# A change to a kernel

A Trainium2 kernel in raw Bass. Each change is traced through the code before it is run; then its result is given, and at the end why.

## The inputs

From the reference program:

~~~python
kernel_name = 'mk_gnn_resnorm_d1_gnn_r8_cb563f'
_drawn_inputs = setup_inputs
def setup_inputs(seed: int=0):
    np.random.seed(seed)
    _w = jnp.asarray
    def _rec_inputs():
        import jax
        import jax.numpy as jnp
        _gk = jax.random.key(seed)
        x = -0.0008691 + 1 * jax.random.normal(jax.random.fold_in(_gk, 1), (12500, 128), jnp.float32)
        _s = jax.random.randint(jax.random.fold_in(_gk, 2), (100000,), 0, 12500, jnp.int32)
        _d = jax.random.randint(jax.random.fold_in(_gk, 3), (100000,), 0, 12500, jnp.int32)
        _loop = jnp.arange(12500, dtype=jnp.int32)
        src = jnp.concatenate([_s, _d, _loop])
        dst = jnp.concatenate([_d, _s, _loop])
        _o = jnp.argsort(dst, stable=True)
        src = src[_o]
        dst = dst[_o]
        return (x, src, dst)
    x, src, dst = _rec_inputs()
    def _L0_gnn_setup():
        import jax, jax.numpy as jnp
        import numpy as np
        N_NODES = 1250
        N_EDGES = 80000
        D_IN = 128
        D_OUT = 128
        key = jax.random.key(seed)
        ks = jax.random.split(key, 8)
        x = jax.random.normal(ks[0], (N_NODES, D_IN), dtype=jnp.float32)
        edge_index = jax.random.randint(ks[1], (2, N_EDGES), 0, N_NODES, dtype=jnp.int64)
        batch = jnp.zeros((N_NODES,), dtype=jnp.int64)
        s_in = 1.0 / np.sqrt(D_IN)
        s_out = 1.0 / np.sqrt(D_OUT)
        W_lin = jax.random.uniform(ks[2], (D_OUT, D_IN), jnp.float32, -s_in, s_in)
        b_lin = jax.random.uniform(ks[3], (D_OUT,), jnp.float32, -s_in, s_in)
        W_gate = jax.random.uniform(ks[4], (1, D_IN), jnp.float32, -s_in, s_in)
        b_gate = jax.random.uniform(ks[5], (1,), jnp.float32, -s_in, s_in)
        W_out = jax.random.uniform(ks[6], (D_OUT, D_OUT), jnp.float32, -s_out, s_out)
        b_out = jax.random.uniform(ks[7], (D_OUT,), jnp.float32, -s_out, s_out)
        return {'x': x, 'edge_index': edge_index, 'batch': batch, 'W_lin': W_lin, 'b_lin': b_lin, 'W_gate': W_gate, 'b_gate': b_gate, 'W_out': W_out, 'b_out': b_out}
    _L0_gnn_all = _L0_gnn_setup()
    _L0_gnn_in = {k: v for k, v in _L0_gnn_all.items() if k in ('W_lin', 'b_lin', 'W_gate', 'b_gate', 'W_out', 'b_out')}
    del _L0_gnn_all
    return {'x': x, 'src': src, 'dst': dst, 'L0_gnn_W_lin': _L0_gnn_in['W_lin'], 'L0_gnn_b_lin': _L0_gnn_in['b_lin'], 'L0_gnn_W_gate': _L0_gnn_in['W_gate'], 'L0_gnn_b_gate': _L0_gnn_in['b_gate'], 'L0_gnn_W_out': _L0_gnn_in['W_out'], 'L0_gnn_b_out': _L0_gnn_in['b_out']}
def setup_inputs(seed=0):
    import zlib
    import numpy as np
    out = dict(_drawn_inputs(seed))
    spreads = {}
    factors = {}
    for name, (base, spread) in spreads.items():
        noise = np.random.default_rng([zlib.crc32(name.encode()), seed]).standard_normal(out[name].shape)
        drawn = base * np.exp(spread * noise) if base else spread * noise
        out[name] = jnp.asarray(drawn.astype(out[name].dtype))
    for name, factor in factors.items():
        out[name] = (out[name] * factor).astype(out[name].dtype)
    return out
~~~

## The kernel

This version passes the check below. Parts that the changes do not touch are left out, as marked.

~~~python
import numpy as np
import concourse.bass as bass
from concourse import mybir
from contextlib import ExitStack
F32 = mybir.dt.float32
BF16 = mybir.dt.bfloat16
I32 = mybir.dt.int32
ALU = mybir.AluOpType
ACT = mybir.ActivationFunctionType
AX = mybir.AxisListType
ENGINE = mybir.EngineType
P = 128
NODES, FEAT, EDGES = 12500, 128, 212500
BLOCKS = -(-NODES // P)
LAST_ROWS = NODES - (BLOCKS - 1) * P
DST_BITS, PLACE_BITS = 14, 8
BLOCK_SHIFT = DST_BITS + PLACE_BITS
KEY_BASE = 0x40000000
PAD_PLACE = 255
DST_MASK, PLACE_MASK = (1 << DST_BITS) - 1, (1 << PLACE_BITS) - 1
LAST_KEY = KEY_BASE | (BLOCKS - 1) << BLOCK_SHIFT | PAD_PLACE << DST_BITS
LOG_COLS, LOG_ROWS = 8, 7
BIG = 7
LOG_BIG = LOG_COLS + LOG_ROWS
LOG_KEYS = LOG_BIG + 3
BCOLS = 1 << LOG_COLS
COLS = BIG * BCOLS
KEYS = P * COLS
HALF = COLS // 2
BANK = 512
PARTS = [(0, 4), (4, 7)]
LAG = 2
MAIN_COLS = 1656
REST_ROWS, REST_COLS = 14, 38
PAD_AT = MAIN_COLS + REST_COLS
TAIL_ROWS = 16
LO, HI, HCOLS = 16, 7, 4
EDGE_COLS = 1696
HGROUPS = EDGE_COLS // HCOLS
T = 40
CHUNKS = 44
TILES = (EDGES + BLOCKS * (P - 1)) // P
BATCH = 4
NB = T // BATCH
EARLY = T // 2
WIDTH = FEAT + 1
ROW = FEAT + 2
NODE_ROWS, NODE_COLS = 125, 100
GATE_COLS = 10
NEG = -1.0e30
GB = 7
GROUPS = BLOCKS // GB
def check_shapes():
    assert P * MAIN_COLS + REST_ROWS * REST_COLS == EDGES and NODE_ROWS * NODE_COLS == NODES
    assert EARLY % BATCH == 0 and CHUNKS % 4 == 0 and (CHUNKS - 1) * T + EARLY < TILES <= CHUNKS * T and (CHUNKS + 1) * T * P < KEYS + TAIL_ROWS * P
    assert PAD_AT + BLOCKS <= COLS and PAD_AT <= EDGE_COLS <= COLS and PARTS[1][0] * BCOLS <= MAIN_COLS and HALF >= GB * FEAT and GB == 7
    assert LO * HI >= BLOCKS and BLOCKS % GB == 0 and GROUPS % 2 == 0
def as_float(bits):
    return float(np.array([bits], np.uint32).view(np.float32)[0])
def graph_attention(nc, x, src, dst, w_lin, b_lin, w_gate, b_gate, w_out, b_out, out):
    check_shapes()
    with ExitStack() as ctx:
        def sb(name, shape, dt=F32):
            return ctx.enter_context(nc.sbuf_tensor(name, shape, dt))
        def sem(name):
            return ctx.enter_context(nc.semaphore(name))
        table = nc.dram_tensor("node_table", (NODES, ROW), F32).ap()
        skeys = nc.dram_tensor("sorted_keys", (1 + KEYS + TAIL_ROWS * P,), I32).ap()
        rows_a, rows_b = sb("rows_a", [P, COLS]), sb("rows_b", [P, COLS])
        turn_a, turn_b = sb("turn_a", [P, COLS]), sb("turn_b", [P, COLS])
# ... lines 71 to 73 left out
        nodes_sb = sb("nodes_sb", [P, 13000])
# ... lines 75 to 129 left out
        weights = [sb(f"weights{k}", [P, 2, T]) for k in range(2)]
        spread = sb("spread", [P, 2 * BATCH, P])
        def again(buf, k, width):
            return buf[:, k * HALF:k * HALF + GB * width].rearrange("p (c f) -> p c f", f=width)
        x_grp, y_grp, pooled = ([again(buf, k, FEAT) for k in range(2)] for buf in (rows_a, rows_b, turn_a))
        resid = [again(turn_b, k, FEAT) for k in range(2)]
        pooled_t = [arena[:, k * HALF:k * HALF + GB * P].rearrange("p (c f) -> p c f", f=P) for k in range(2)]
        free_at = 2 * T * ROW
        inv_den = arena[:, free_at:free_at + BLOCKS]
        ratio = arena[:, free_at + BLOCKS:free_at + 2 * BLOCKS]
        share = arena[:, free_at + 2 * BLOCKS:free_at + 8 * BLOCKS].rearrange("p (b k) -> p b k", k=6)
        share_t = [sb(f"share_t{k}", [6 * GB, P], BF16) for k in range(2)]
        bias_at_i, bias_at = (arena[0:2, free_at + (8 + k * 9) * BLOCKS:free_at + (17 + k * 9) * BLOCKS].bitcast(dt)
# ... lines 143 to 148 left out
        mean_var = [sb(f"mean_var{k}", [P, GB, 2]) for k in range(2)]
        std, inv_std, shift = ([sb(f"{name}{k}", [P, GB]) for k in range(2)] for name in ("std", "inv_std", "shift"))
        bank = [ctx.enter_context(nc.psum_tensor(f"bank{k}", [P, 512], F32)) for k in range(8)]
        hist_ps = bank[7][0:LO * HCOLS, 0:HI * HCOLS].rearrange("p (h k) -> p h k", k=HCOLS)
# ... lines 153 to 158 left out
        def tile_ps(slot):
            return bank[slot // 2][:, (slot % 2) * 256:(slot % 2) * 256 + WIDTH]
        src_loaded, dst_loaded, x_loaded, weights_loaded = sem("src_loaded"), sem("dst_loaded"), sem("x_loaded"), sem("weights_loaded")
        iotas_ready, consts_ready = sem("iotas_ready"), sem("consts_ready")
        prod_ready, prod_used, gates_ready, ones_ready = sem("prod_ready"), sem("prod_used"), sem("gates_ready"), sem("ones_ready")
        table_stored, keys_stored, zero_ready = sem("table_stored"), sem("keys_stored"), sem("zero_ready")
        onehots_ready, hist_ready, spread_ready, counts_ready = sem("onehots_ready"), sem("hist_ready"), sem("spread_ready"), sem("counts_ready")
        wo_turned, wo_copied, wc_ready, wc_copied = sem("wo_turned"), sem("wo_copied"), sem("wc_ready"), sem("wc_copied")
        bias_iota_ready, bias_split, bias_spread, bias_copied = sem("bias_iota_ready"), sem("bias_split"), sem("bias_spread"), sem("bias_copied")
        steps_done, turned, turn_copied = ([sem(f"{name}{g}") for g in range(2)] for name in ("steps_done", "turned", "turn_copied"))
        part_stored = [sem(f"part_stored{g}") for g in range(2)]
        blank_ready, sums_blank = sem("blank_ready"), sem("sums_blank")
        k3_loaded = [sem(f"k3_loaded{k}") for k in range(2)]
        k3_used = sem("k3_used")
        prep_done, prep_turned, prep_copied = sem("prep_done"), sem("prep_turned"), sem("prep_copied")
        rows_gathered = [sem(f"rows_gathered{k}") for k in range(2)]
        gather_buf_free, late_gathered = sem("gather_buf_free"), sem("late_gathered")
        gates_turned, run_max_done, tile_max_turned, carry_done, carry_turned = (
            sem("gates_turned"), sem("run_max_done"), sem("tile_max_turned"), sem("carry_done"), sem("carry_turned"))
        expo_done, expo_turned, weights_ready = sem("expo_done"), sem("expo_turned"), sem("weights_ready")
        spread_done, tiles_summed, sums_added = sem("spread_done"), sem("tiles_summed"), sem("sums_added")
        x_in = [sem(f"x_in{k}") for k in range(2)]
        dens_ready, pooled_ready, pooled_turned, pooled_copied, y_ready, y_used = (
            sem("dens_ready"), sem("pooled_ready"), sem("pooled_turned"), sem("pooled_copied"), sem("y_ready"), sem("y_used"))
        var_ready, std_ready, norm_ready, out_ready = sem("var_ready"), sem("std_ready"), sem("norm_ready"), sem("out_ready")
        normalised = sem("normalised")
        stored = [sem(f"stored{k}") for k in range(2)]
        to_cols, to_rows = {}, {}
        steps = LOG_COLS * (LOG_COLS - 1) // 2
        for k in range(LOG_COLS, LOG_KEYS + 1):
            steps += 1 + max(0, k - LOG_BIG)
            to_cols[k] = steps
            steps += min(k - LOG_COLS, LOG_ROWS)
            to_rows[k] = steps
            steps += LOG_COLS
        all_steps = steps
        turning = [(k, back, g, at[k]) for k in range(LOG_COLS + 1, LOG_KEYS + 1) for back, at in enumerate((to_cols, to_rows)) for g in range(2)]
        def cols_of(g):
            return slice(PARTS[g][0] * BCOLS, PARTS[g][1] * BCOLS)
        def banks_of(k, back, g):
            lo, hi = PARTS[g][0] * BCOLS, PARTS[g][1] * BCOLS
            for n in range(2):
                at = lo + n * BANK
                yield bank[4 * back + 2 * g + n], at, min(BANK, hi - at), 4 * (k - LOG_COLS - 1) + 2 * back + n + 1
        def loop(engine, start, end):
            return nc.Fori(start, end, engines=[engine], hint_back_edge=True)
        block = ctx.enter_context(nc.Block())
        def group_of(a, g, parts):
            if parts == "whole":
                return a[bass.ds(g * GB * P, GB * P), :].rearrange("(c p) f -> p c f", p=P)
            if parts == "full":
                return a[g * GB * P:g * GB * P + (GB - 1) * P, :].rearrange("(c p) f -> p c f", p=P)
            return a[NODES - LAST_ROWS:NODES, :]
        @block.sync
        def _(sp):
# ... lines 214 to 226 left out
            def store_keys(g):
                sp.wait_ge(steps_done[g], all_steps)
                lo, hi = PARTS[g]
                sp.dma_start(skeys[1 + lo * P * BCOLS:1 + hi * P * BCOLS].rearrange("(b p c) -> p b c", p=P, c=BCOLS),
                             rows_a.ap().bitcast(I32)[:, cols_of(g)].rearrange("p (b c) -> p b c", c=BCOLS)).then_inc(part_stored[g], 16)
            def load_chunk(i, par):
                for shift in range(3):
                    sp.dma_start(k3[par][:, shift, :],
                                 skeys[bass.ds(i * (T * P) + shift, T * P)].rearrange("(t n) -> t n", n=P)).then_inc(k3_loaded[par], 16)
            store_keys(0)
            sp.wait_ge(keys_stored, 32)
            sp.wait_ge(part_stored[0], 16)
            load_chunk(0, 0)
            store_keys(1)
            sp.wait_ge(part_stored[1], 16)
            with sp.Fori(0, CHUNKS // 2 - 1) as j:
                sp.wait_ge(k3_used, 2 * j + 1)
                load_chunk(2 * j + 1, 1)
                sp.wait_ge(k3_used, 2 * j + 2)
                load_chunk(2 * j + 2, 0)
            sp.wait_ge(k3_used, CHUNKS - 1)
            load_chunk(CHUNKS - 1, 1)
            def load_x(g, par, last=False):
                if last:
                    sp.dma_start(x_grp[par][:, 0:GB - 1, :], group_of(x, g, "full")).then_inc(x_in[par], 16)
                    sp.dma_start(x_grp[par][0:LAST_ROWS, GB - 1, :], group_of(x, g, "rest")).then_inc(x_in[par], 16)
                else:
                    sp.dma_start(x_grp[par][:, :, :], group_of(x, g, "whole")).then_inc(x_in[par], 16)
            def store(g, par, last=False):
                sp.wait_ge(out_ready, g + 1)
                if last:
                    sp.dma_start(group_of(out, g, "full"), y_grp[par][:, 0:GB - 1, :]).then_inc(stored[par], 16)
                    sp.dma_start(group_of(out, g, "rest"), y_grp[par][0:LAST_ROWS, GB - 1, :]).then_inc(stored[par], 16)
                else:
                    sp.dma_start(group_of(out, g, "whole"), y_grp[par][:, :, :]).then_inc(stored[par], 16)
            def step(g, par, last=False):
                sp.wait_ge(y_used, g + 3)
                load_x(g + 2, par, last)
                store(g, par)
            load_x(0, 0)
            load_x(1, 1)
            with sp.Fori(0, GROUPS // 2 - 2) as j:
                step(2 * j, 0)
                step(2 * j + 1, 1)
            step(GROUPS - 4, 0)
            step(GROUPS - 3, 1, last=True)
            store(GROUPS - 2, 0)
            store(GROUPS - 1, 1, last=True)
            sp.wait_ge(stored[0], 16 * (GROUPS // 2))
            sp.wait_ge(stored[1], 16 * (GROUPS // 2 + 1))
            sp.wait_ge(table_stored, 16)
        @block.gpsimd
        def _(pool):
            pool.iota(iota_i[:, :], [[1, P]], base=0, channel_multiplier=0)
            pool.iota(part_idx_i[:, :], [[1, 1]], base=0, channel_multiplier=1)
            pool.iota(padkey_i[:, :], [[1, BLOCKS]], base=0, channel_multiplier=0)
            pool.iota(diag_i[:, :, :], [[-1, HCOLS], [-HCOLS, LO]], base=0, channel_multiplier=1)
            pool.drain().then_inc(iotas_ready, 1)
            pool.wait_ge(x_loaded, 16)
            pool.wait_ge(weights_loaded, 16 * 6)
            pool.memset(node_rows[:, :, FEAT:FEAT + 1], 1.0).then_inc(ones_ready, 1)
            for c in range(NODE_COLS // GATE_COLS):
                if c > 0:
                    pool.wait_ge(prod_used, c)
                pool.tensor_tensor(gate_prod[0:NODE_ROWS], node_rows[:, c * GATE_COLS:(c + 1) * GATE_COLS, 0:FEAT],
                                   wg[0:NODE_ROWS].unsqueeze(1).to_broadcast([NODE_ROWS, GATE_COLS, FEAT]),
                                   ALU.mult).then_inc(prod_ready, 1)
            pool.wait_ge(table_stored, 16)
            pool.memset(sums, 0.0).then_inc(sums_blank, 1)
            pool.wait_ge(hist_ready, 1)
            pool.iota(bias_at_i[:, :, :, :], [[-6, GB], [-1, 3], [1, 6 * GB]], base=0, channel_multiplier=-3)
            pool.drain().then_inc(bias_iota_ready, 1)
            def gather(par, tiles, gathered):
                for t in tiles:
                    pool.indirect_dma_start(out=gathered_rows[par][:, t, :], out_offset=None, in_=table[:, :],
                                            in_offset=bass.IndirectOffsetOnAxis(ap=gather_at[par][:, t:t + 1], axis=0)
                                            ).then_inc(gathered, 16)
            def gather_chunks(j, last=False):
                for c in range(4):
                    par = c % 2
                    pool.wait_ge(prep_copied, 4 * j + (c + 1))
                    pool.wait_ge(gather_buf_free, 4 * j + (c + 1))
                    pool.nop(nofuse=True)
                    early = EARLY if last and c == 3 else T
                    gather(par, range(early), rows_gathered[par])
                    gather(par, range(early, TILES - (CHUNKS - 1) * T if last and c == 3 else T), late_gathered)
            with loop(ENGINE.Pool, 0, CHUNKS // 4 - 1) as j:
                gather_chunks(j)
            gather_chunks(CHUNKS // 4 - 1, last=True)
            def pool_group(g, par):
                if not (isinstance(g, int) and g < 2):
                    pool.wait_ge(pooled_turned, g - 1)
                here = sums[:, bass.ds(g * GB * WIDTH, GB * WIDTH)].rearrange("p (c w) -> p c w", w=WIDTH)
                pool.tensor_tensor(pooled[par][:, :, :], here[:, :, 0:FEAT],
                                   inv_den[:, bass.ds(g * GB, GB)].unsqueeze(2).to_broadcast([P, GB, FEAT]),
                                   ALU.mult).then_inc(pooled_ready, 1)
            pool.wait_ge(dens_ready, 1)
            pool_group(0, 0)
            pool_group(1, 1)
            with loop(ENGINE.Pool, 1, GROUPS // 2) as j:
                pool_group(2 * j, 0)
                pool_group(2 * j + 1, 1)
        @block.scalar
        def _(act):
            act.dma_start(wg[:, :], w_gate.partition_broadcast(P)).then_inc(weights_loaded, 16)
            act.dma_start(bg[:, :], b_gate.rearrange("(a n) -> a n", a=1).partition_broadcast(P)).then_inc(weights_loaded, 16)
            act.dma_start(wl_sb[:, :], w_lin).then_inc(weights_loaded, 16)
            act.dma_start(wo_sb[:, :], w_out).then_inc(weights_loaded, 16)
            act.dma_start(bl_col[:, :], b_lin.rearrange("(n a) -> n a", a=1)).then_inc(weights_loaded, 16)
            act.dma_start(bias2[1:2, :], b_out.rearrange("(a n) -> a n", a=1)).then_inc(weights_loaded, 16)
            act.wait_ge(wo_turned, 1)
            act.activation(wo_t[:, :], bank[4][:, 0:P], ACT.Copy).then_inc(wo_copied, 1)
            act.wait_ge(wc_ready, 1)
            act.activation(wc_t[:, :], bank[5][:, 0:P], ACT.Copy)
            act.activation(bias2[0:1, :], bank[5][0:1, P:2 * P], ACT.Copy).then_inc(wc_copied, 1)
            act.wait_ge(weights_loaded, 16 * 6)
            for c in range(NODE_COLS // GATE_COLS):
                act.wait_ge(prod_ready, c + 1)
                for n in range(GATE_COLS):
                    at = c * GATE_COLS + n
# ... lines 347 to 357 left out
            def copy_prep(i, par):
                act.wait_ge(prep_turned, i + 1)
                act.activation(gather_at[par][:, :], prep_ps[:, 0, :], ACT.Copy)
                act.activation(place_t[par][:, :], prep_ps[:, 1, :], ACT.Copy)
                act.activation(offs[par][:, :], tile_block_ps, ACT.Copy)
                act.activation(tile_pen[par][:, :], tile_pen_ps, ACT.Copy)
                act.drain().then_inc(prep_copied, 1)
            def weigh(i, par, tiles=slice(0, T)):
                act.wait_ge(expo_turned, i + 1)
                act.activation(weights[par][:, :, tiles], expo_ps[:, :, tiles], ACT.Exp).then_inc(weights_ready, 1)
# ... lines 368 to 371 left out
            last.then_inc(bias_copied, 1)
            with loop(ENGINE.Activation, 0, CHUNKS // 2 - 1) as j:
                for par in range(2):
                    copy_prep(2 * j + (par + 1), 1 - par)
                    weigh(2 * j + par, par)
            copy_prep(CHUNKS - 1, 1)
            weigh(CHUNKS - 2, 0)
            weigh(CHUNKS - 1, 1, slice(0, EARLY))
            weigh(CHUNKS, 1, slice(EARLY, T))
            def copy_pooled(g, par):
                act.wait_ge(pooled_turned, g + 1)
                for c, n in ((0, 4), (4, GB - 4)):
                    act.activation(pooled_t[par][:, c:c + n, :], bank[2 * par + c // 4][:, 0:n * P].rearrange("p (c f) -> p c f", f=P), ACT.Copy)
                act.activation(share_t[par][:, :], bank[2 * par + 1][0:6 * GB, 3 * P:], ACT.Copy)
                act.drain().then_inc(pooled_copied, 1)
            def take_root(g, par):
                act.wait_ge(var_ready, g + 1)
                act.activation(std[par][:, :], mean_var[par][:, :, 1], ACT.Sqrt, bias=eps_col[:, 0:1]).then_inc(std_ready, 1)
            def normalise(g, par, stores):
                act.wait_ge(norm_ready, g + 1)
                if stores is not None:
                    act.wait_ge(stored[par], stores)
                for c in range(GB):
                    last = act.activation(y_grp[par][:, c, :], resid[par][:, c, :], ACT.Identity,
                                          scale=inv_std[par][:, c:c + 1], bias=shift[par][:, c:c + 1])
                    if c in (3, GB - 1):
                        last.then_inc(normalised, 1)
                act.drain().then_inc(out_ready, 1)
            act.activation(std[0][:, 0:1], eps_col[:, :], ACT.Sqrt)
            copy_pooled(0, 0)
            copy_pooled(1, 1)
            def step(g, par, stores, more=True):
                take_root(g, par)
                if more:
                    copy_pooled(g + 2, par)
                normalise(g, par, stores)
            step(0, 0, None)
            step(1, 1, None)
            with loop(ENGINE.Activation, 1, GROUPS // 2 - 1) as j:
                step(2 * j, 0, 16 * j)
                step(2 * j + 1, 1, 16 * j)
            step(GROUPS - 2, 0, 16 * (GROUPS // 2 - 1), more=False)
            step(GROUPS - 1, 1, 16 * (GROUPS // 2 - 1), more=False)
        @block.tensor
        def _(pe):
            pe.wait_ge(weights_loaded, 16 * 6)
            pe.wait_ge(consts_ready, 1)
            pe.nop(nofuse=True)
            pe.transpose(bank[4][:, 0:P], wo_sb[:, :], ident[:, :]).then_inc(wo_turned, 1)
            pe.wait_ge(wo_copied, 1)
            pe.matmul(bank[5][:, 0:P], lhsT=wl_sb[:, :], rhs=wo_t[:, :], start=True, stop=True)
            pe.matmul(bank[5][0:1, P:2 * P], lhsT=bl_col[:, :], rhs=wo_t[:, :], start=True, stop=True).then_inc(wc_ready, 1)
            pe.wait_ge(onehots_ready, 1)
            for g in range(HGROUPS):
# ... lines 426 to 430 left out
            pe.matmul(count_ps, lhsT=ones[0:LO * HCOLS, :], rhs=hist_spread[:, :, :].rearrange("p h l -> p (h l)"),
                      start=True, stop=True).then_inc(counts_ready, 1)
            for k, back, g, steps in turning:
                if back:
# ... lines 435 to 443 left out
            def turn_prep(i):
                pe.wait_ge(prep_done, i + 1)
                if not (isinstance(i, int) and i == 0):
                    pe.wait_ge(prep_copied, i)
                pe.nop(nofuse=True)
                pe.transpose(prep_ps[:, 0, :], dst_f[:, :], ident[0:T, 0:T])
                pe.transpose(prep_ps[:, 1, :], place_f[:, :], ident[0:T, 0:T])
                pe.transpose(tile_block_ps, sums_at[:, :], ident[0:T, 0:T])
            def turn_pen(i, par):
                pe.transpose(tile_pen_ps, pen_tile[par][:, P - 1:P], ident[0:T, 0:T]).then_inc(prep_turned, 1)
# ... lines 454 to 462 left out
            def turn_softmax(i, par, n=T):
                pe.nop(nofuse=True)
                pe.transpose(gate_rows[0:n], gathered_rows[par][:, 0:n, FEAT + 1], ident[:, :]).then_inc(gates_turned, 1)
                pe.wait_ge(run_max_done, i + 1)
                pe.nop(nofuse=True)
                pe.transpose(tile_max_ps[:, 0:n], run_max[0:n, P - 1:P], ident[0:n, 0:n]).then_inc(tile_max_turned, 1)
                pe.wait_ge(carry_done, i + 1)
                pe.nop(nofuse=True)
                pe.transpose(carry_ps[0:n], carry[0:1, 0:n], ident[0:1, 0:1]).then_inc(carry_turned, 1)
                pe.wait_ge(expo_done, i + 1)
                pe.nop(nofuse=True)
                pe.transpose(expo_ps[:, 0, 0:n], expo[0:n, 0, :], ident[0:n, 0:n])
                pe.transpose(expo_ps[:, 1, 0:n], expo[0:n, 1, :], ident[0:n, 0:n]).then_inc(expo_turned, 1)
            def sum_tiles(i, par, batches):
                for b in batches:
                    pe.wait_ge(spread_done, i * NB + (b + 1))
                    pe.wait_ge(sums_added, i * T + (b + 1) * BATCH)
                    for u in range(BATCH):
                        slot = (b % 2) * BATCH + u
                        last = pe.matmul(tile_ps(slot), lhsT=spread[:, slot, :],
                                         rhs=gathered_rows[par][:, b * BATCH + u, 0:WIDTH], start=True, stop=True)
                    last.then_inc(tiles_summed, 1)
            with loop(ENGINE.PE, 0, CHUNKS // 2 - 1) as j:
                for par in range(2):
                    i = 2 * j + par
# ... lines 488 to 492 left out
                    pe.drain().then_inc(gather_buf_free, 1)
            turn_prep(CHUNKS - 1)
            turn_pen(CHUNKS - 1, 1)
            pe.wait_ge(rows_gathered[0], 16 * T * (CHUNKS // 2))
            turn_softmax(CHUNKS - 2, 0)
            sum_tiles(CHUNKS - 2, 0, range(NB))
            pe.wait_ge(rows_gathered[1], 16 * T * (CHUNKS // 2 - 1) + 16 * EARLY)
            turn_softmax(CHUNKS - 1, 1, EARLY)
            sum_tiles(CHUNKS - 1, 1, range(EARLY // BATCH))
            pe.wait_ge(late_gathered, 16 * (TILES - (CHUNKS - 1) * T - EARLY))
            turn_softmax(CHUNKS, 1)
            sum_tiles(CHUNKS - 1, 1, range(EARLY // BATCH, NB))
            def turn_pooled(g, par):
                pe.wait_ge(pooled_ready, g + 1)
                if g >= 2:
                    pe.wait_ge(pooled_copied, g - 1)
                for c in range(GB):
                    pe.transpose(bank[2 * par + c // 4][:, (c % 4) * P:(c % 4 + 1) * P], pooled[par][:, c, :], ident[:, :])
                pe.transpose(bank[2 * par + 1][0:6 * GB, 3 * P:], share[:, g * GB:(g + 1) * GB, :].rearrange("p c k -> p (c k)"),
                             ident[:, :]).then_inc(pooled_turned, 1)
            def project(g, par):
                pe.wait_ge(pooled_copied, g + 1)
                pe.wait_ge(y_used, g + 1)
                for c in range(GB):
                    to = bank[4 + 2 * par + c // 4][:, (c % 4) * P:(c % 4 + 1) * P]
                    pe.matmul(to, lhsT=pooled_t[par][:, c, :], rhs=wc_t[:, :], start=True, stop=False)
                    last = pe.matmul(to, lhsT=share_t[par][:, :], rhs=bias_of[:, c, :], start=False, stop=True)
                last.then_inc(y_ready, 1)
            turn_pooled(0, 0)
            turn_pooled(1, 1)
            for g in range(GROUPS):
                project(g, g % 2)
                if g + 2 < GROUPS:
                    turn_pooled(g + 2, g % 2)
        @block.vector
        def _(dve):
            dve.memset(zero_key[:, :], 0).then_inc(zero_ready, 1)
# ... lines 530 to 538 left out
            dve.tensor_copy(part_idx[:, :], part_idx_i[:, :])
            dve.tensor_scalar(diag_eq[:, :, :], diag_i[:, :, :], 0.0, None, ALU.is_equal)
            dve.tensor_scalar(padkey_i[:, :], padkey_i[:, :], BLOCK_SHIFT, KEY_BASE | PAD_PLACE << DST_BITS,
                              ALU.logical_shift_left, ALU.bitwise_or)
            dve.memset(bit_i[:, 0:1], 1)
            dve.drain()
            dve.tensor_scalar(ident[:, :], iota_row[:, :], part_idx[:, 0:1], None, ALU.is_equal)
            dve.tensor_reduce(same_col[:, :], diag_eq[:, :, :], AX.X, ALU.add)
            dve.tensor_reduce(is_lo[:, :], diag_eq[:, :, :].rearrange("p k l -> p l k"), AX.X, ALU.add)
            for k in range(LOG_ROWS):
                dve.tensor_scalar(bit_i[:, k + 1:k + 2], part_idx_i[:, :], k, 1, ALU.logical_shift_right, ALU.bitwise_and)
            dve.drain()
            dve.tensor_scalar(signs[:, :], bit_i[:, :], 2.0, -1.0, ALU.mult, ALU.add)
            dve.drain().then_inc(consts_ready, 1)
            dve.tensor_tensor(flips[:, :], signs[:, 1:], signs[:, 0:LOG_ROWS], ALU.mult)
            e = slice(0, P), slice(0, EDGE_COLS)
            dve.wait_ge(src_loaded, 32)
# ... lines 556 to 565 left out
            dve.tensor_scalar(part_i[e], src_i[e], 7, LO - 1, ALU.logical_shift_right, ALU.bitwise_and)
            dve.tensor_scalar(part2_i, src_i[e], 11, None, ALU.logical_shift_right)
            dve.drain()
            lo_b, hi_b = (lohi_b[:, k * EDGE_COLS:(k + 1) * EDGE_COLS].rearrange("p (g k) -> p g k", k=HCOLS) for k in range(2))
# ... lines 570 to 602 left out
            def after_last(g):
                if done[g]:
                    dve.wait_ge(steps_done[g], done[g])
            def step_ends(g, ins):
                ins.then_inc(steps_done[g], 1)
                done[g] += 1
            def exchange_mirrored(g, a, b, k):
                va, vb = (v[:, cols_of(g)].rearrange("p (a t j) -> p a t j", t=2, j=1 << (k - 1)) for v in (a, b))
                after_last(g)
                dve.tensor_tensor(vb[:, :, 0, :], va[:, :, 0, :], va[:, :, 1, ::-1], ALU.min)
                step_ends(g, dve.tensor_tensor(vb[:, :, 1, :], va[:, :, 0, ::-1], va[:, :, 1, :], ALU.max))
            def exchange(g, a, b, s):
                va, vb = (v[:, cols_of(g)].rearrange("p (a t j) -> p a t j", t=2, j=1 << s) for v in (a, b))
                after_last(g)
                dve.tensor_tensor(vb[:, :, 0, :], va[:, :, 0, :], va[:, :, 1, :], ALU.min)
                step_ends(g, dve.tensor_tensor(vb[:, :, 1, :], va[:, :, 0, :], va[:, :, 1, :], ALU.max))
            def exchange_big(g, a, b, s):
                va, vb = (v[:, :].rearrange("p (b c) -> p b c", c=BCOLS) for v in (a, b))
                after_last(g)
                blocks = range(*PARTS[g])
                for n in blocks:
                    mate = n + (1 << s)
                    if not n >> s & 1 and mate < BIG:
                        dve.tensor_tensor(vb[:, n, :], va[:, n, :], va[:, mate, :], ALU.min)
                        ins = dve.tensor_tensor(vb[:, mate, :], va[:, n, :], va[:, mate, :], ALU.max)
                    elif not n >> s & 1:
                        ins = dve.tensor_copy(vb[:, n, :], va[:, n, :])
                step_ends(g, ins)
            def sign_of(k, n):
                return 1 if k == LOG_KEYS or n >> (k - LOG_BIG) & 1 else -1
# ... lines 633 to 647 left out
            def short_phases(g):
                n = 0
                for k in range(1, LOG_COLS):
                    for s in reversed(range(k)):
                        if s == k - 1:
                            exchange_mirrored(g, rows[n % 2], rows[1 - n % 2], k)
                        else:
                            exchange(g, rows[n % 2], rows[1 - n % 2], s)
                        n += 1
                assert n % 2 == 0
# ... lines 658 to 673 left out
            def by_turns(steps, lag):
                for n in range(len(steps) + lag):
                    if n < len(steps):
                        sort_step(0, *steps[n])
                    if n >= lag:
                        sort_step(1, *steps[n - lag])
# ... lines 680 to 686 left out
            dve.tensor_tensor(hist_spread[:, :, :], hist_sum[:, :].unsqueeze(2).to_broadcast([q, HI, LO]),
                              is_lo[:, :].unsqueeze(1).to_broadcast([q, HI, LO]), ALU.mult).then_inc(spread_ready, 1)
            dve.wait_ge(counts_ready, 1)
            dve.tensor_scalar(padn_i[:, :], count_ps[:, 0:BLOCKS], -1.0, None, ALU.mult)
# ... lines 691 to 698 left out
            def kinds(k, lengths):
                return [(k, kind, n) for kind, length in lengths for n in range(length)]
            def in_rows(k):
                return kinds(k, (("rows", LOG_COLS),)) + kinds(k + 1, (("signs", 1), ("big", max(0, k + 1 - LOG_BIG))))
# ... lines 703 to 728 left out
            dve.wait_ge(sums_blank, 1)
            dve.drain().then_inc(sums_added, 2 * BATCH)
            def softmax(i, par, n=T):
                dve.wait_ge(gates_turned, i + 1)
                dve.tensor_tensor_scan(run_max[0:n, :], pen[par][0:n, 0, :], gate_rows[0:n], NEG, ALU.add, ALU.max)
                dve.drain().then_inc(run_max_done, 1)
                dve.wait_ge(tile_max_turned, i + 1)
                dve.tensor_tensor_scan(carry[0:1, 1:n + 1], tile_pen[par][:, 0:n], tile_max_ps[:, 0:n], carry[0:1, 0:1], ALU.add, ALU.max)
                dve.drain().then_inc(carry_done, 1)
                dve.wait_ge(carry_turned, i + 1)
                dve.tensor_copy(carry_col[0:n, :], carry_ps[0:n])
                if n == T:
                    dve.tensor_copy(carry[0:1, 0:1], carry[0:1, T:T + 1])
                dve.drain()
                dve.scalar_tensor_tensor(run_max2[0:n, :], pen_tile[par][0:n, :], carry_col[0:n, 0:1], run_max[0:n, :], ALU.add, ALU.max)
                dve.drain()
                dve.tensor_tensor_scan(seg_max[0:n, ::-1], pen[par][0:n, 1, ::-1], run_max2[0:n, ::-1], NEG, ALU.add, ALU.max)
                dve.drain()
                dve.tensor_tensor(expo[0:n, 0, :], gate_rows[0:n], seg_max[0:n, :], ALU.subtract)
                dve.scalar_tensor_tensor(drop[0:n, :], carry_col[0:n, :], seg_max[0:n, 0:1], goes_on[par][0:n, :], ALU.subtract, ALU.mult)
                dve.drain()
                dve.tensor_scalar(expo[0:n, 1, :], iota_row[0:n, :], prev_place[par][0:n, 0:1], drop[0:n, 0:1], ALU.is_equal, ALU.mult)
                dve.drain().then_inc(expo_done, 1)
            def spread_tile(par, t, slot):
                return dve.tensor_scalar(spread[:, slot, :], iota_row[:, :], place_t[par][:, t:t + 1],
                                         weights[par][:, 0, t:t + 1], ALU.is_equal, ALU.mult)
            def add_tile(i, par, t, slot, at_col):
                here = sums[:, bass.ds(at_col, WIDTH)]
                dve.wait_ge(sums_added, i * T + (t + 2 * BATCH))
                dve.scalar_tensor_tensor(here, here, weights[par][:, 1, t:t + 1], tile_ps(slot), ALU.mult, ALU.add).then_inc(sums_added, 1)
            dve.wait_ge(bias_iota_ready, 1)
            dve.tensor_scalar(bias_at[:, :, :, :], bias_at_i[:, :, :, :], 0.0, None, ALU.is_equal)
            dve.wait_ge(wc_copied, 1)
            left = bias2[:, :]
            for k in range(3):
                dve.tensor_copy(bias_part_b[:, :], left)
                dve.drain()
                dve.tensor_copy(bias_parts[:, k, :], bias_part_b[:, :])
                dve.drain()
                if k < 2:
                    dve.tensor_tensor(bias_left[:, k, :], left, bias_parts[:, k, :], ALU.subtract)
                    left = bias_left[:, k, :]
                    dve.drain()
            dve.drain().then_inc(bias_split, 1)
            def add_tiles(i, softmaxes, par, batches):
                dve.wait_ge(weights_ready, softmaxes)
                dve.wait_ge(prep_copied, i + 1)
                dve.nop(nofuse=True)
                at_cols = {}
                first, end = batches[0], batches[-1] + 1
                for b in range(first, end + 2):
                    if b < end and (b - first) % 2 == 0:
                        n = min(2, end - b) * BATCH
                        got = nc.values_load_multi_w_load_instructions(
                            offs[par][0:1, b * BATCH:b * BATCH + n], engines=[mybir.EngineType.DVE], min_val=0,
                            max_val=(BLOCKS - 1) * WIDTH, skip_runtime_bounds_check_because="a block times the width")[1]
                        at_cols.update({b * BATCH + k: got[k] for k in range(n)})
                    if b >= first + 2:
                        dve.wait_ge(tiles_summed, i * NB + (b - 1))
                    for u in range(BATCH):
                        slot = (b % 2) * BATCH + u
                        if b < end:
                            ins = spread_tile(par, b * BATCH + u, slot)
                            if u == BATCH - 1:
                                ins.then_inc(spread_done, 1)
                        if b >= first + 2:
                            t = (b - 2) * BATCH + u
                            add_tile(i, par, t, slot, at_cols[t])
            with loop(ENGINE.DVE, 0, CHUNKS // 2 - 1) as j:
                for par in range(2):
                    i = 2 * j + par
                    prepare(i + 1, j + par, 1 - par)
                    softmax(i, par)
                    add_tiles(i, i + 1, par, range(NB))
            prepare(CHUNKS - 1, CHUNKS // 2 - 1, 1)
            softmax(CHUNKS - 2, 0)
            add_tiles(CHUNKS - 2, CHUNKS - 1, 0, range(NB))
            softmax(CHUNKS - 1, 1, EARLY)
            add_tiles(CHUNKS - 1, CHUNKS, 1, range(EARLY // BATCH))
            softmax(CHUNKS, 1)
            add_tiles(CHUNKS - 1, CHUNKS + 1, 1, range(EARLY // BATCH, NB))
            dve.memset(share[:, :, 3:6], 1.0)
            dve.drain()
            dens = sums.rearrange("p (b w) -> p b w", w=WIDTH)[:, :, FEAT]
            dve.tensor_scalar(inv_den, dens, 1e-16, None, ALU.add)
            dve.drain()
            dve.reciprocal(inv_den, inv_den)
            dve.drain()
            dve.tensor_tensor(ratio, dens, inv_den, ALU.mult)
            dve.drain()
            dve.tensor_scalar(share[:, :, 0:3], ratio.unsqueeze(2).to_broadcast([P, BLOCKS, 3]), 0.5, None, ALU.is_gt)
            dve.drain().then_inc(dens_ready, 1)
            dve.drain().then_inc(y_used, 2)
            def add_x(g, par, x_count, peeled=None):
                dve.wait_ge(x_in[par], x_count)
                dve.wait_ge(y_ready, g + 1)
                for c, n in ((0, 4), (4, GB - 4)):
                    if peeled != "first":
                        dve.wait_ge(normalised, 2 * g - 3 + c // 4)
                    ps = bank[4 + 2 * par + c // 4][:, 0:n * P].rearrange("p (c f) -> p c f", f=P)
                    dve.tensor_tensor(resid[par][:, c:c + n, :], ps, x_grp[par][:, c:c + n, :], ALU.add)
                dve.drain().then_inc(y_used, 1)
            def measure(g, par):
                for c in range(GB):
                    dve.bn_stats(stats[:, c, :], resid[par][:, c, :])
                dve.drain()
                for c in range(GB):
                    dve.bn_aggr(mean_var[par][:, c, :], stats[:, c, :])
                dve.drain().then_inc(var_ready, 1)
            def scale_and_shift(g, par):
                dve.wait_ge(std_ready, g + 1)
                dve.reciprocal(inv_std[par][:, :], std[par][:, :])
                dve.drain()
                dve.scalar_tensor_tensor(shift[par][:, :], mean_var[par][:, :, 0], -1.0, inv_std[par][:, :], ALU.mult, ALU.mult)
                dve.drain().then_inc(norm_ready, 1)
            def step(g, par, x_count, peeled=None):
                add_x(g, par, x_count, peeled)
                if not (isinstance(g, int) and g == 0):
                    scale_and_shift(g - 1, 1 - par)
                measure(g, par)
            step(0, 0, 16, "first")
            step(1, 1, 16, "first")
            with loop(ENGINE.DVE, 1, GROUPS // 2 - 1) as j:
                step(2 * j, 0, 16 * j + 16)
                step(2 * j + 1, 1, 16 * j + 16)
            step(GROUPS - 2, 0, 16 * (GROUPS // 2))
            step(GROUPS - 1, 1, 16 * (GROUPS // 2 + 1))
            scale_and_shift(GROUPS - 1, 1)
_INS = ['x', 'src', 'dst', 'L0_gnn_W_lin', 'L0_gnn_b_lin', 'L0_gnn_W_gate', 'L0_gnn_b_gate', 'L0_gnn_W_out', 'L0_gnn_b_out']
def kernel(**inputs):
    import concourse.bacc as bacc
    from concourse.bass_utils import run_bass_kernel_spmd as run
    nc = bacc.Bacc("TRN2", target_bir_lowering=False, num_devices=1)
    arrays, args = {}, []
    for name in _INS:
        a = np.ascontiguousarray(inputs[name])
        arrays[f"in_{name}"] = a
        args.append(nc.dram_tensor(f"in_{name}", a.shape, mybir.dt.from_np(a.dtype), kind="ExternalInput").ap())
    out = nc.dram_tensor("out_0", (NODES, FEAT), F32, kind="ExternalOutput").ap()
# ... lines 868 to 871 left out
~~~

## The check

Each version is built for the chip and then run in the instruction-level simulator with its race detector on. The run must end, and the outputs must be finite and agree with the reference within bounds. A version can fail by a data race, a semaphore race, a deadlock, NaN or inf, wrong values, a read of memory that it has not written, or a refusal by the build. The simulator fills memory that was never written with NaN and refuses most reads of bytes that still belong to an earlier tile.

## Change 1, to the kernel above

~~~diff
--- before.py
+++ after.py
@@ -42,13 +42,14 @@
 TILES = (EDGES + BLOCKS * (P - 1)) // P
 BATCH = 4
 NB = T // BATCH
-EARLY = T // 2
+EARLY = 4 * BATCH
 WIDTH = FEAT + 1
 ROW = FEAT + 2
 NODE_ROWS, NODE_COLS = 125, 100
 GATE_COLS = 10
 NEG = -1.0e30
 GB = 7
+ACT_BLOCKS = 5
 GROUPS = BLOCKS // GB
 def check_shapes():
     assert P * MAIN_COLS + REST_ROWS * REST_COLS == EDGES and NODE_ROWS * NODE_COLS == NODES
@@ -181,7 +182,8 @@
         dens_ready, pooled_ready, pooled_turned, pooled_copied, y_ready, y_used = (
             sem("dens_ready"), sem("pooled_ready"), sem("pooled_turned"), sem("pooled_copied"), sem("y_ready"), sem("y_used"))
         var_ready, std_ready, norm_ready, out_ready = sem("var_ready"), sem("std_ready"), sem("norm_ready"), sem("out_ready")
-        normalised = sem("normalised")
+        rest_ready = sem("rest_ready")
+        normalised, share_ready = sem("normalised"), sem("share_ready")
         stored = [sem(f"stored{k}") for k in range(2)]
         to_cols, to_rows = {}, {}
         steps = LOG_COLS * (LOG_COLS - 1) // 2
@@ -254,6 +256,7 @@
                     sp.dma_start(x_grp[par][:, :, :], group_of(x, g, "whole")).then_inc(x_in[par], 16)
             def store(g, par, last=False):
                 sp.wait_ge(out_ready, g + 1)
+                sp.wait_ge(rest_ready, g + 1)
                 if last:
                     sp.dma_start(group_of(out, g, "full"), y_grp[par][:, 0:GB - 1, :]).then_inc(stored[par], 16)
                     sp.dma_start(group_of(out, g, "rest"), y_grp[par][0:LAST_ROWS, GB - 1, :]).then_inc(stored[par], 16)
@@ -321,11 +324,26 @@
                                    inv_den[:, bass.ds(g * GB, GB)].unsqueeze(2).to_broadcast([P, GB, FEAT]),
                                    ALU.mult).then_inc(pooled_ready, 1)
             pool.wait_ge(dens_ready, 1)
+            def normalise_rest(g, par, stores):
+                pool.wait_ge(norm_ready, g + 1)
+                if stores is not None:
+                    pool.wait_ge(stored[par], stores)
+                pool.nop(nofuse=True)
+                for c in range(ACT_BLOCKS, GB):
+                    pool.tensor_scalar(y_grp[par][:, c, :], resid[par][:, c, :], inv_std[par][:, c:c + 1], shift[par][:, c:c + 1],
+                                       ALU.mult, ALU.add)
+                pool.drain().then_inc(rest_ready, 1)
             pool_group(0, 0)
             pool_group(1, 1)
-            with loop(ENGINE.Pool, 1, GROUPS // 2) as j:
-                pool_group(2 * j, 0)
-                pool_group(2 * j + 1, 1)
+            for g in range(2):
+                pool_group(g + 2, g)
+                normalise_rest(g, g, None)
+            with loop(ENGINE.Pool, 1, GROUPS // 2 - 1) as j:
+                for par in range(2):
+                    pool_group(2 * j + (par + 2), par)
+                    normalise_rest(2 * j + par, par, 16 * j)
+            for par in range(2):
+                normalise_rest(GROUPS - 2 + par, par, 16 * (GROUPS // 2 - 1))
         @block.scalar
         def _(act):
             act.dma_start(wg[:, :], w_gate.partition_broadcast(P)).then_inc(weights_loaded, 16)
@@ -391,10 +409,10 @@
                 act.wait_ge(norm_ready, g + 1)
                 if stores is not None:
                     act.wait_ge(stored[par], stores)
-                for c in range(GB):
+                for c in range(ACT_BLOCKS):
                     last = act.activation(y_grp[par][:, c, :], resid[par][:, c, :], ACT.Identity,
                                           scale=inv_std[par][:, c:c + 1], bias=shift[par][:, c:c + 1])
-                    if c in (3, GB - 1):
+                    if c in (3, ACT_BLOCKS - 1):
                         last.then_inc(normalised, 1)
                 act.drain().then_inc(out_ready, 1)
             act.activation(std[0][:, 0:1], eps_col[:, :], ACT.Sqrt)
@@ -508,6 +526,8 @@
                     pe.wait_ge(pooled_copied, g - 1)
                 for c in range(GB):
                     pe.transpose(bank[2 * par + c // 4][:, (c % 4) * P:(c % 4 + 1) * P], pooled[par][:, c, :], ident[:, :])
+                if g == 0:
+                    pe.wait_ge(share_ready, 1)
                 pe.transpose(bank[2 * par + 1][0:6 * GB, 3 * P:], share[:, g * GB:(g + 1) * GB, :].rearrange("p c k -> p (c k)"),
                              ident[:, :]).then_inc(pooled_turned, 1)
             def project(g, par):
@@ -770,6 +790,7 @@
                     left = bias_left[:, k, :]
                     dve.drain()
             dve.drain().then_inc(bias_split, 1)
+            dve.memset(share[:, :, 3:6], 1.0)
             def add_tiles(i, softmaxes, par, batches):
                 dve.wait_ge(weights_ready, softmaxes)
                 dve.wait_ge(prep_copied, i + 1)
@@ -807,17 +828,15 @@
             add_tiles(CHUNKS - 1, CHUNKS, 1, range(EARLY // BATCH))
             softmax(CHUNKS, 1)
             add_tiles(CHUNKS - 1, CHUNKS + 1, 1, range(EARLY // BATCH, NB))
-            dve.memset(share[:, :, 3:6], 1.0)
-            dve.drain()
             dens = sums.rearrange("p (b w) -> p b w", w=WIDTH)[:, :, FEAT]
             dve.tensor_scalar(inv_den, dens, 1e-16, None, ALU.add)
             dve.drain()
             dve.reciprocal(inv_den, inv_den)
-            dve.drain()
+            dve.drain().then_inc(dens_ready, 1)
             dve.tensor_tensor(ratio, dens, inv_den, ALU.mult)
             dve.drain()
             dve.tensor_scalar(share[:, :, 0:3], ratio.unsqueeze(2).to_broadcast([P, BLOCKS, 3]), 0.5, None, ALU.is_gt)
-            dve.drain().then_inc(dens_ready, 1)
+            dve.drain().then_inc(share_ready, 1)
             dve.drain().then_inc(y_used, 2)
             def add_x(g, par, x_count, peeled=None):
                 dve.wait_ge(x_in[par], x_count)
@@ -825,6 +844,8 @@
                 for c, n in ((0, 4), (4, GB - 4)):
                     if peeled != "first":
                         dve.wait_ge(normalised, 2 * g - 3 + c // 4)
+                        if c > 0:
+                            dve.wait_ge(rest_ready, g - 1)
                     ps = bank[4 + 2 * par + c // 4][:, 0:n * P].rearrange("p (c f) -> p c f", f=P)
                     dve.tensor_tensor(resid[par][:, c:c + n, :], ps, x_grp[par][:, c:c + n, :], ALU.add)
                 dve.drain().then_inc(y_used, 1)
~~~

### Trace

1. The diff in order.
- `EARLY` goes from 20 to 16. It touches the last chunk's gathers, softmax, batches and `rows_gathered[1]`/`late_gathered` counts.
- `ACT_BLOCKS = 5` is new.
- Semaphores `rest_ready` and `share_ready` are new.
- SP `store` also waits for `rest_ready`.
- Pool gets `normalise_rest` on blocks 5 and 6 of `y_grp`, reading `resid`, `inv_std` and `shift`. Its group loop is rebuilt.
- ACT `normalise` handles blocks 0 to 4, with `normalised` at c = 3 and c = 4.
- PE waits for `share_ready` in `turn_pooled(0)`.
- DVE: the memset of `share[:, :, 3:6]` moves ahead of the chunk loop.
- DVE: `dens_ready` moves to after the reciprocal, and `share_ready` takes its old place.
- DVE: `add_x` waits for `rest_ready` before blocks 4 to 6.

2. `EARLY` constants. BLOCKS = 98 and TILES = (212500 + 98*127)//128 = 1757. The assert needs 43*40 + 16 = 1736 < 1757 <= 1760, and 16 % 4 = 0; both hold. Pool gathers tiles 0..15 of chunk 43 on `rows_gathered[1]`, which ends at 16*40*21 + 256, exactly PE's wait. Late tiles are 16..36, 21 of them, and PE waits 16*(1757-1720-16) = 336. The counts match.

3. `EARLY` in the batches. `add_tiles(43, 44, 1, range(4))` runs b = 0..5, loads offsets at b = 0 and 2, and adds tiles 0..15. The second call has first = 4, end = 10, loads at 4, 6 and 8 with n = 8, and covers tiles 16..39. At b = 6 it waits `tiles_summed` >= 430 + 5, which is batch 4 finished, before `spread_tile` rewrites slots 0..3 and `add_tile` reads them. PE's batch 4 waits `sums_added` >= 1720 + 20. The initial 8 plus 1720 plus the early 16 give 1744, so it proceeds. Batch 6 needs 1748, met after batch 4's adds, which use the same slots.

4. Is the partial softmax still consistent? With n = 16, `carry[0:1, 0:1]` is untouched because `n == T` is false, so the full pass restarts from the same carry. ACT writes weights 0:16, then 16:40. Could the second pass overwrite `expo_ps` while ACT reads it? PE gets there only after `spread_done` for the early batches, and DVE signals those only after `weights_ready` >= 44. Closed.

5. The early memset of `share`. `free_at` = 10400, so `share` lies at arena columns 10596..11183. `bias_at_i` starts at 11184 with `bias_at` behind it, and `inv_den`/`ratio` end at 10596, so the neighbours do not overlap. Does another engine still use those bytes for phase one? Before the memset DVE waits `bias_iota_ready`, which Pool raises after `hist_ready`, and `sums_blank`, which follows `table_stored`. The histogram matmuls, the gate products and the table store are therefore behind it. The arena's definition and `prepare` are left out, so an alias inside the chunk loop cannot be inspected; the printed views show none. The later write takes only columns 0:3.

6. The earlier `dens_ready`. Pool reads `sums` and `inv_den` after a drain that follows the reciprocal. DVE afterwards only reads them, writing `ratio` and `share[:, :, 0:3]`. Pool writes `pooled` over `turn_a`, and the DVE operations now overlapping it touch arena and sums only. PE's transposes into banks 0 and 1 meet no DVE PSUM access, since the remaining DVE work there is all SBUF. The transpose of `share` in group 0 stands behind `share_ready`, whose drain follows both the memset and the `is_gt`. Group 1 and later follow on PE's in-order queue.

7. Could the new Pool order deadlock? Pool runs groups 0, 1, then 2, rest 0, 3, rest 1.
- `normalise_rest(0)` needs `norm_ready` 1, from `scale_and_shift(0)` in DVE step 1, after `add_x(1)`, which needs `project(1)`.
- PE runs project 0, turn 2, project 1. Turn 2 needs `pool_group(2)`, already issued.
- Middle, g = 6: rest 6 needs `project(7)`, behind `turn_pooled(8)`, and `pool_group(8)` precedes rest 6. `add_x(7)` needs `rest_ready` 6, meaning rest 5 finished, which is earlier.
- Last: the loop j = 1..5 covers pool groups 4..13 and rests 2..11, and the tail covers rests 12 and 13. `norm_ready` reaches 14 with the final `scale_and_shift`.

No cycle exists. ACT's `copy_pooled(g+2)` depends on the same already issued turn.

8. Reuse of `resid`. `add_x(g)` writes blocks 4..6 after `rest_ready` >= g-1, so rests 0..g-2 are complete; g = 2 needs 1, g = 13 needs 12. ACT still increments `normalised` twice per group. The wait 2g-3 means block 3 of group g-2 was read, and 2g-2 means block 4 was. Blocks 0..3 never conflict with ACT reading block 4.

9. Can DVE overwrite `inv_std[par]` or `shift[par]` under Pool? `scale_and_shift(g-1)` runs in step g after `add_x(g)`, with rests through g-2 complete. The preceding user of that parity is g-3. The final `scale_and_shift(13, 1)` follows `rest_ready` >= 12, covering group 11. Closed by the new wait in `add_x`.

10. Reuse of `y_grp`. Pool waits `stored[par]` >= 16*j for group 2j+par, exactly j earlier stores of that parity; the tail waits 96. The next store of that parity cannot start until both `out_ready` and `rest_ready` pass, so no later DMA's increments can fill an earlier wait. SP stores only after ACT and Pool drains. For groups 0 and 1, `norm_ready` orders Pool behind the old work on `rows_b`.

11. SP progress: `step(g)` loads x for g+2 before the store waits. Rest g needs x only for g+1, already loaded, so the extra wait blocks nothing needed.

12. Operand legality. Pool's `tensor_scalar` reads SBUF fp32 `resid` and two fp32 [P, 1] scalars of equal dtype, and writes SBUF; no PSUM is involved. The Trainium skill's GPSIMD page warns that a Pool instruction reading partitions another core just wrote needs a wait; here each partition reads its own, DVE-written bytes behind a semaphore. Multiply then add gives x*inv_std + shift, ACT's Identity result up to rounding.

13. Forecast: every count closes. The riskiest new access is Pool's read of `resid`, `inv_std` and `shift` against DVE's next group, closed by `dve.wait_ge(rest_ready, g - 1)`. The remaining doubt is the unseen arena layout under the earlier memset. The change should pass.

Verdict before the run: it passes the check (chance of passing: 87 in 100).

### Result

The version failed with a data race.

~~~text
RaceCondition: Single-core race (core 0)
READ(nodes_sb) without proper synchronization with prior op WRITE(nodes_sb) which is DVE instruction #5348, but this READ is only synchronized with DVE instructions through #5347.
Prior Instruction I-6630 : DVE TensorScalarPtr out=[dt.float32@nodes_sb_set:R[DVE_tmp_6628][[13000, 128], [1, 129]]] in=[dt.float32@nodes_sb_set:R[DVE_tmp_6628][[13000, 128], [1, 129]], dt.float32@weights1_set+79:[[80, 128], [1, 1]], dt.float32@bank3_set+256:[[512, 128], [1, 129]]] op0=AluOpType.mult reverse0=False op1=AluOpType.add reverse1=False apply_transpose=False is_tensor_scalar_addr=False is_scalar_tensor_tensor=True is_tensor_tensor_scan=False negate_second_output=False  update:S[sums_added]++1
Current Instruction I-6631 : DVE TensorScalarPtr out=[dt.float32@arena_set+10400:[[21200, 128], [1, 98]]] in=[dt.float32@nodes_sb_set+128:[[13000, 128], [129, 98]], 0.0000000000000001] op0=AluOpType.add reverse0=False op1=AluOpType.bypass reverse1=False apply_transpose=False is_tensor_scalar_addr=False is_scalar_tensor_tensor=False is_tensor_tensor_scan=False negate_second_output=False 
~~~

## Trying a fix

The message pairs two DVE instructions. Prior I-6630, `DVE instruction #5348`, is the last `add_tile`: it writes 129 columns of `nodes_sb` and raises `sums_added`. Current I-6631 reads 98 columns from +128 at step 129, the `dens` view, to write `inv_den` at arena 10400; it is synchronized only through #5347. The last `add_tiles` call ends without a drain. Before the change, `dve.memset(share[:, :, 3:6], 1.0)` and the `dve.drain()` after it stood between the calls and `dens`, and that drain ordered the sums. Change 1 moved the memset and deleted its drain too. A repair has to complete the last addition before the first read of `dens`. A drain there covers every tile and changes no count; the early memset and split signals can stay.

~~~diff
--- before.py
+++ after.py
@@ -829,4 +829,5 @@
             softmax(CHUNKS, 1)
             add_tiles(CHUNKS - 1, CHUNKS + 1, 1, range(EARLY // BATCH, NB))
+            dve.drain()
             dens = sums.rearrange("p (b w) -> p b w", w=WIDTH)[:, :, FEAT]
             dve.tensor_scalar(inv_den, dens, 1e-16, None, ALU.add)
~~~

The restored drain stands after the last write of `sums` and before the first read, so I-6631 is ordered behind I-6630. `dens_ready` follows it, so the reads of `sums` by Pool are covered as well. No semaphore count or memory size changes. What remains is a fault that the stop at this race hid: the new Pool work on `resid` and `y_grp`, or the `share_ready` wait. Their printed waits close on recount, so passing is likely. Chance of passing: 90 in 100.

The patched version passed the check.

The run confirms that one `dve.drain()` before `dens` closes the race, with the rest of change 1 in place; the patched version was not run on a chip. It cures the fault by completing the last addition before DVE reads the sums. A wait there for `sums_added` at `CHUNKS * T + 2 * BATCH`, which is 1768, is another repair.

## Why change 1 failed

The deciding rule comes from the Trainium skill's VectorE page: the pipeline flush after each op does not make a same-engine read after write safe, and stale reads were measured. The hazard is real on the chip, but whether this strided read would reach the written element while it is still stale is not settled.

The trace in hindsight. Step 1 recorded that "the memset of `share[:, :, 3:6]` moves" but omitted the `dve.drain()` deleted beside it. Step 5 then examined only the memset's new place, and no step examined the gap left at the old one.

Step 6 settled Pool's later read of `sums` and the chain after `dve.reciprocal(inv_den, inv_den)`, but did not examine DVE's own first read, `dve.tensor_scalar(inv_den, dens, ...)`. The printed diff shows the removed drain, and `add_tile` shows that its only wait comes before its write, so the missing order could be found before the run.

Step 13's "every count closes" held for the counts but did not cover this dependency, and its doubt about the arena layout pointed elsewhere. The counts in steps 2 and 3 and the columns in step 5 hold on recount.

To carry over. When a change takes away a `drain`, alone or together with the instruction beside it, check the instructions before it against those after it for a same-engine dependence that no other drain or wait orders, such as an accumulation followed by a read of its sums.
